# A change to a kernel

A Trainium2 kernel in raw Bass. Each change is traced through the code before it is run; then its result is given, and at the end why.

## The inputs

The reference program's inputs, by name, type and shape:

~~~text
L0_attn_emb: float32 [4, 1024, 128]
L0_attn_Wa_w: float32 [8, 128, 128]
L0_attn_Wa_b: float32 [8, 128]
L0_attn_Wb_w: float32 [8, 128, 128]
L0_attn_Wb_b: float32 [8, 128]
L0_attn_C_w: float32 [8, 128, 128]
L0_attn_C_b: float32 [8, 128]
L0_attn_D_w: float32 [128, 128]
L0_attn_D_b: float32 [128]
L0_attn_Wout_w: float32 [128, 128]
L0_attn_Wout_b: float32 [128]
L0_attn_hn_g: float32 [8, 128]
L0_attn_hn_b: float32 [8, 128]
L0_attn_head_w: float32 [8]
L0_attn_ffn1_w: float32 [512, 128]
L0_attn_ffn1_b: float32 [512]
L0_attn_ffn2_w: float32 [128, 512]
L0_attn_ffn2_b: float32 [128]
L0_attn_proj_w: float32 [128, 128]
L0_attn_proj_b: float32 [128]
L0_attn_norm_g: float32 [128]
L0_attn_norm_b: float32 [128]
L0_ffn_Wfc_s: float32 [128, 512]
L0_ffn_bfc_s: float32 [512]
L0_ffn_Wproj_s: float32 [512, 128]
L0_ffn_bproj_s: float32 [128]
L0_ffn_Wr: float32 [128, 8]
L0_ffn_Wfc: float32 [8, 128, 512]
L0_ffn_bfc: float32 [8, 512]
L0_ffn_Wproj: float32 [8, 512, 128]
L0_ffn_bproj: float32 [8, 128]
L1_attn_Wq: float32 [128, 128]
L1_attn_bq: float32 [128]
L1_attn_Wk: float32 [128, 128]
L1_attn_bk: float32 [128]
L1_attn_Wv: float32 [128, 128]
L1_attn_bv: float32 [128]
L1_attn_Wo: float32 [128, 128]
L1_attn_bo: float32 [128]
L1_ffn_W1: float32 [512, 128]
L1_ffn_b1: float32 [512]
L1_ffn_W2: float32 [128, 512]
L1_ffn_b2: float32 [128]
~~~

## The kernel

This version passes the check below. Parts that the changes do not touch are left out, as marked.

~~~python
from contextlib import ExitStack
import concourse.bass as bass
from concourse import mybir
F32 = mybir.dt.float32
F32R = mybir.dt.float32r
F16 = mybir.dt.float16
U32 = mybir.dt.uint32
I32 = mybir.dt.int32
ACT = mybir.ActivationFunctionType
ALU = mybir.AluOpType
AX_X = mybir.AxisListType.X
P = 128
# ... lines 13 to 42 left out
def macaron_kernel(nc, t):
# ... lines 44 to 47 left out
    TW = TB * P
# ... lines 49 to 52 left out
    HC = t["w_mlp"].shape[2] // (2 * P)
    NH = t["wa"].shape[1]
# ... lines 55 to 63 left out
    SLOTS = [s for q in range(4) for s in (3 * q, 3 * q + 1, 3 * q + 2, FULL + q)] + list(range(12, FULL)) + list(range(FULL + 4, LISTED))
# ... lines 65 to 69 left out
    with ExitStack() as ctx:
# ... lines 71 to 74 left out
        bank = [ctx.enter_context(nc.psum_tensor(f"bank{n}", [P, TW], F32)) for n in range(8)]
# ... lines 76 to 101 left out
        hn_g, hn_b, f1b, f2b, bq, b1, b2, nb = col(NH), col(NH), col(HC), col(1), col(1), col(HC), col(1), col(1)
# ... lines 103 to 120 left out
        before = sb("before", [P, P])
# ... lines 122 to 133 left out
        hid_lo = sb("hid_lo", [P, 2 * HC, TW], F32R)
# ... lines 135 to 226 left out
        moe_totals = dict(
# ... lines 228 to 230 left out
            table_ready=2, stores_known=1, taken=LISTED, x_hi_ready=LISTED, x_lo_ready=LISTED, up_done=STEPS, gelu_done=STEPS, lo_done=LISTED * HC,
# ... lines 232 to 292 left out
        def normalize_for_route(dve, s, i):
            dve.wait_ge(*s.at("rstd_ready", i + 1))
            for n in range(i * TB, (i + 1) * TB):
                ins = nc.vector.tensor_scalar(xn_all[:, n], X[:, n], mv_all[:, n, 0:1], rstd_all[:, n:n + 1], ALU.subtract, ALU.mult)
# ... lines 297 to 311 left out
        def moe_pe(pe, s, first, turn_next):
# ... lines 313 to 344 left out
            def down(n):
# ... lines 346 to 356 left out
                pe.wait_ge(*s.at("lo_done", n - SHARED + 1))
                nc.tensor.matmul(out[:, 0:width(j)], w_dn(j, 0, c), hid_hi[:, q, 0:width(j)], start=(c == 0), stop=False)
                nc.tensor.matmul(out[:, 0:width(j)], w_dn(j, 1, c), hid_hi[:, q, 0:width(j)], start=False, stop=False)
                nc.tensor.matmul(out[:, 0:width(j)], w_dn(j, 0, c), hid_lo[:, q, 0:width(j)], start=False, stop=(c == HC - 1)).then_inc(s["down_done"], 1)
# ... lines 361 to 404 left out
        def moe_act(act, s, first, parts_next, normalize_next):
# ... lines 406 to 410 left out
            def evict_shared(k):
# ... lines 412 to 414 left out
                nc.scalar.activation(y_f[k % 2], bank[3 + k % 2][:], ACT.Identity, bias=b_dn[:, 0:1]).then_inc(s["tiles_out"], 1)
# ... lines 416 to 420 left out
            def gelu(n):
# ... lines 422 to 428 left out
                if SHARED + HC <= n < LISTS_END + HC:
                    act.wait_ge(*s.at("lo_done", n - SHARED - HC + 1))
                if SHARED + RING <= n < LISTS_END:
                    act.wait_ge(*s.at("down_done", n - RING + 1))
                bias = b_up[:, c:c + 1] if j is None else b_up_of[:, SLOTS[j], c:c + 1]
                w = TW if j is None else width(j)
                if j is not None and not hi_by_dve(n):
                    nc.scalar.activation(hid_hi[:, n % RING, 0:w], bank[up_bank(n)][:, 0:w], ACT.Gelu_apprx_tanh, bias=bias)
                nc.scalar.activation(hid[:, n % HC, 0:w], bank[up_bank(n)][:, 0:w], ACT.Gelu_apprx_tanh, bias=bias).then_inc(s["gelu_done"], 1)
# ... lines 438 to 518 left out
        def moe_fetch_first(pool, s, ring):
            for i, half in ((0, 0), (0, 1), (1, 0)):
                if (i, half) == (0, 1):
                    pool.wait_ge(*s.at("up_done", LISTS_END - 1))
                if (i, half) == (1, 0):
                    pool.wait_ge(*s.at("down_done", LISTS_END))
                for n in range(half * TB, half * TB + TB):
# ... lines 526 to 548 left out
        def moe_dve(dve, steps, s, first, sums_next, rest_next):
            v = nc.vector
            def route():
# ... lines 552 to 566 left out
                v.tensor_tensor(lead[:], top[:, 0], top[:, 1], ALU.subtract).then_inc(s["lead_ready"], 1)
            def find_spots():
# ... lines 569 to 574 left out
                steps.done(v.tensor_tensor(base, upto, newly, ALU.subtract))
# ... lines 576 to 583 left out
                steps.done(v.tensor_tensor(begins[:], ends[:], pairs[:], ALU.subtract))
# ... lines 585 to 589 left out
                steps.link(v.tensor_tensor(single_off[:], single_ends[:], singles[:], ALU.subtract))
# ... lines 591 to 594 left out
                steps.done(v.tensor_tensor(single_off[:], single_off[:], pairs_end[:], ALU.subtract))
# ... lines 596 to 622 left out
            def keep_rows():
# ... lines 624 to 627 left out
                steps.link(v.scalar_tensor_tensor(row_f[:], marks, float(TOKENS // 2), row_over[:], ALU.add, ALU.subtract))
                steps.link(v.tensor_tensor(row_f[:], row_f[:], row_free[:], ALU.add))
                v.tensor_copy(list_row[:], row_f[:]).then_inc(s["rows_ready"], 1)
            def find_experts():
# ... lines 632 to 638 left out
                steps.link(v.tensor_tensor(tab_f[:, 0:HALVES], tab_f[:, 0:HALVES], expert_of[:, FULL:], ALU.subtract))
# ... lines 640 to 676 left out
            def split_weights(m):
                dve.wait_ge(w_hi_ready, m + 1)
                dst = wr[:, m % WRING]
                v.tensor_tensor(dst[:, :, 1], halves(stage[:, m % 2]), dst[:, :, 0].bitcast(F32), ALU.subtract).then_inc(w_lo_ready, 1)
            def rest_of_x(j):
# ... lines 682 to 684 left out
                v.tensor_tensor(xl[:, j % 2, 0:width(j)], bank[7][:, 0:width(j)], xh[:, j % 2, 0:width(j)].bitcast(F32), ALU.subtract)\
                    .then_inc(s["x_lo_ready"], 1)
            def split_hidden(n):
# ... lines 688 to 691 left out
                v.tensor_tensor(hid_lo[:, q, 0:w], hid[:, n % HC, 0:w], hid_hi[:, q, 0:w].bitcast(F32), ALU.subtract).then_inc(s["lo_done"], 1)
# ... lines 693 to 818 left out
        t_r = sb("t_r", [P, 2, HC * P], F32R)
# ... lines 820 to 832 left out
        def setup_dve_at(dve, steps, piece):
# ... lines 834 to 849 left out
            if piece in (2, 3):
                q = piece - 2
                dve.wait_ge(setup_pe, 2 + q)
                half = wz[:, 4 * q:4 * q + 4].rearrange("p h e -> p (h e)")
                v.tensor_tensor(half, half, bank[6][:], ALU.subtract).then_inc(setup_dve, 1)
# ... lines 855 to 862 left out
            if piece == 5:
# ... lines 864 to 869 left out
                v.scalar_tensor_tensor(t_r[:, 0], t1[:], thr[:, 0:1], tern[:], ALU.is_gt, ALU.subtract)
                steps.link(v.scalar_tensor_tensor(t_r[:, 1], flat2, thr[:, 1:2], scratch, ALU.is_gt, ALU.subtract))
# ... lines 872 to 896 left out
        wa_parts, wb_parts = ([as_heads(h[:, q:q + 2]) for h in (hid_hi, hid_lo)] for q in (0, 2))
        dw_parts = [h[:, 4, 0:P] for h in (hid_hi, hid_lo)]
# ... lines 899 to 901 left out
        def mix_sems():
            return {k: sem(f"mix_{k}") for k in (
# ... lines 904 to 906 left out
                "f1_in", "f1_out", "f2_in", "hT_ready", "y_in", "tile_done")}
# ... lines 908 to 925 left out
        def mix_pe(pe, s, after):
# ... lines 927 to 940 left out
            def project_head(q):
# ... lines 942 to 944 left out
                for k, w in enumerate((wa_parts, wb_parts)):
                    if q > 0:
                        pe.wait_ge(s["ab_out"], 2 * q - 1 + k)
                    project(bank[k], [half[:, h] for half in w], i % 2).then_inc(s["ab_in"], 1)
# ... lines 949 to 995 left out
            def y_of(i):
# ... lines 997 to 999 left out
                by_token(1, hT, proj).then_inc(s["y_in"], 1)
# ... lines 1001 to 1043 left out
        def mix_normalize(act, s, i):
# ... lines 1045 to 1047 left out
            for b in range(TB):
                ins = nc.scalar.activation(xn[:, b], X[:, i * TB + b], ACT.Identity, bias=shift_x[:, b:b + 1],
                                           scale=rstd[:, b:b + 1])
            ins.then_inc(s["xn_ready"], 1)
        def mix_act(act, s, after):
# ... lines 1053 to 1060 left out
            def keep_head(q):
# ... lines 1062 to 1065 left out
                nc.scalar.activation(a_sb[:, q % 2], bank[0][:], ACT.Tanh, bias=ba[:, h:h + 1]).then_inc(s["ab_out"], 1)
                act.wait_ge(s["ab_in"], 2 * q + 2)
                nc.scalar.activation(b_sb[:, q % 2], bank[1][:], ACT.Identity, bias=bb[:, h:h + 1]).then_inc(s["ab_out"], 1)
            def keep_dx(i):
# ... lines 1070 to 1072 left out
                nc.scalar.activation(dx[i % 2], bank[6][:], ACT.Identity, bias=db).then_inc(s["dx_ready"], 1)
# ... lines 1074 to 1081 left out
            def normalize_z(i):
# ... lines 1083 to 1085 left out
                for b in range(TB):
                    ins = nc.scalar.activation(u[:, b], z[i % 2][:, b], ACT.Identity, bias=z_shift[:, b:b + 1],
                                               scale=z_rstd[:, b:b + 1])
                ins.then_inc(s["un_ready"], 1)
            def keep_u(i):
# ... lines 1091 to 1093 left out
                nc.scalar.activation(uT[:], bank[6][:], ACT.Identity, bias=nb).then_inc(s["uT_ready"], 1)
            def gelu(i, n):
                for c in (2 * n, 2 * n + 1):
# ... lines 1097 to 1099 left out
                    nc.scalar.activation(gelu_sb[:, c], bank[7 - c % 2][:], ACT.Gelu, bias=f1b[:, c:c + 1]).then_inc(s["f1_out"], 1)
# ... lines 1101 to 1201 left out
        def mix_rest_of_x(dve, s, i):
            dve.wait_ge(s["x_hi_ready"], i + 1)
            nc.vector.tensor_tensor(xl[:, i % 2], bank[7][:], xh[:, i % 2].bitcast(F32), ALU.subtract).then_inc(s["x_lo_ready"], 1)
        def mix_low_parts(dve, s):
            dve.wait_ge(s["rstd_ready"], 1)
            dve.wait_ge(s["w_hi_ready"], 3)
            for w, parts in ((wa[:], wa_parts), (wb[:], wb_parts), (dw, dw_parts)):
                nc.vector.tensor_tensor(parts[1], w, parts[0].bitcast(F32), ALU.subtract).then_inc(s["w_lo_ready"], 1)
        def mix_dve(dve, steps, s, moe, after):
# ... lines 1211 to 1242 left out
            def h_of(i):
                dve.wait_ge(s["f2_in"], i + 1)
                if i > 0:
                    dve.wait_ge(s["y_in"], i)
# ... lines 1247 to 1261 left out
            def add_to_x(i):
                dve.wait_ge(s["y_in"], i + 1)
# ... lines 1264 to 1266 left out
            rows_at = (zrow[:], projb_row)
            v.tensor_tensor(mix_sign, ident[:, 1:2].broadcast_to([P, P]), ident[:, 0:1].broadcast_to([P, P]), ALU.subtract)
            for k in range(2):
                ins = v.tensor_copy(mix_hi[:, k], rows_at[k])
            steps.link(ins)
            for k in range(2):
                ins = v.scalar_tensor_tensor(mix_rows[:, k].rearrange("r (b e) -> r b e", e=P),
                                             rows_at[k].unsqueeze(1).broadcast_to([P, TB, P]), ident[:, 1:2],
                                             mix_hi[:, k].bitcast(F32).unsqueeze(1).broadcast_to([P, TB, P]), ALU.mult, ALU.subtract)
            ins.then_inc(s["rows_ready"], 1)
            all_stored(dve, moe)
            for n in range(MIX_SLOTS):
                phase = n % NH
                tile, before_it, two_before = mix_tiles(n)
                add_at = 1 if n < NH else 0
                if phase in (add_at, add_at + 1) and n // NH + 1 < TILES:
                    mix_combine(dve, steps, moe, tile + 1, phase - add_at)
                if phase == H_AT and two_before is not None:
                    h_of(two_before)
                if phase == ADD_X and two_before is not None:
                    add_to_x(two_before)
                if phase == REST_X and n // NH + 1 < TILES:
                    mix_rest_of_x(dve, s, tile + 1)
                if 0 <= n - 1 < HEADS:
                    o_of_head(n - 1)
                    carry_head(n - 1)
                if n < HEADS:
                    scan_head(n)
                if 0 <= n - 2 < HEADS:
                    head_stats(n - 2)
                if phase == add_at + 1 and n // NH + 1 < TILES:
                    mix_x_stats(dve, steps, s, tile + 1)
                if phase == 3 and before_it is not None:
                    find_z_stats(before_it)
                if phase == UN and before_it is not None:
                    u_of(before_it)
                if n == max(NORMS_AHEAD):
                    dve.wait_ge(s["p_in"], HEADS)
                for i in NORMS_AHEAD.get(n, ()):
                    normalize_for_route(dve, after, i)
                for i in STATS_AHEAD.get(n, ()):
                    find_stats(dve, steps, after, i)
            dve.wait_ge(s["tile_done"], TILES)
            dve.sem_inc(phase_done, 1)
        CHUNKS = BLOCKS
        PER_BATCH = SEQ // P
        HALF = LH * HD * HD // 2
        assert HALF == TW and TB == 4
        ADD_ROWS, STATS_1, TURN_1, UP_1, DOWN_1, BACK_1, TURN_LA, VK, QS, CHUNK_0 = range(10)
        KEEP_Y, OUT, NORM_3, TURN_3, UP_3, DOWN_3, BACK_3 = range(CHUNK_0 + TB, CHUNK_0 + TB + 7)
        BEATS = TB * (TILES - 1) + BACK_3 + 1
        def tile_at(beat, lag):
            i, rest = divmod(beat - lag, TB)
            return i if rest == 0 and 0 <= i < TILES else None
        def chunk_at(beat):
            g = beat - CHUNK_0
            return g if 0 <= g < CHUNKS else None
        def fills(beat):
            return beat < CHUNK_0
        def parts_at(beat):
            if beat < CHUNK_0 - 4:
                return []
            if beat == CHUNK_0 - 4:
                return range(TOP * TB, 2 * TOP * TB)
            first = {CHUNK_0 - 3: 0, CHUNK_0 - 2: 0, CHUNK_0 - 1: 2, CHUNK_0: 4, CHUNK_0 + 1: 4}
            at = 2 * TOP * TB + sum(n for b, n in first.items() if b < beat) + 2 * max(0, beat - CHUNK_0 - 2)
            return [n for n in range(at, at + first.get(beat, 2)) if n < TOP * TB * (TILES - 1)]
        kv = [w[:].rearrange("p (h a) e -> p h (a e)", h=2) for w in (wa, wb)]
        tri, same_head = wz[:, 0], wz[:, 1]
        la_tok = [[spare[:, 4 * m + k].rearrange("p (b e) -> p b e", b=TB) for k in range(3)] for m in range(2)]
        qT = [spare[:, 4 * m + 3] for m in range(2)]
        qz = gate_b
        y_tok = part[:].rearrange("p (b e) -> p b e", b=TB)
        yT_la = acc
        state = u[:, 0:2]
        bias_rows = hid_hi[:, 0:4]
        bias_hi = hid_hi[:, 4]
        bias_sign = hid_hi[:, 5, 0:P]
        ln_stat, ln_mv, ln_ve, ln_rstd3, ln_shift = ([sb(f"{k}_{n}", shape) for n in range(3)] for k, shape in (
            ("l1_stats", [P, TB, 6]), ("l1_mv", [P, TB, 2]), ("l1_ve", [P, TB]), ("l1_rstd", [P, TB]), ("l1_shift", [P, TB])))
# ... lines 1347 to 1353 stand in the diff
        ff_turn_bank, ff_down_bank, ff_back_bank = [7, None, 5], [7, None, 6], [4, None, 6]
        def l1_sems():
            ln = ("stats_ready", "rstd_ready", "xn_ready", "xn_turned")
            ff = ("x_hi", "x_lo", "up_in", "up_out", "down_in", "down_out", "back_in", "tile_done")
            s = {k: [sem(f"l1_{k}_{n}") for n in range(3)] for k in ln}
# ... lines 1359 to 1365 stand in the diff
        def l1_take(pe, s, i, n, out):
            pe.wait_ge(s["xn_ready"][n], i + 1)
            turn(pe, out, lambda b: ln_xn[n][:, b]).then_inc(s["xn_turned"][n], 1)
        def l1_pe(pe, s):
            def ff_turn(i, n):
                if n == 0 and i > 0:
                    pe.wait_ge(s["down_out"][0], i)
                if n == 2 and i + 3 < TILES:
                    pe.wait_ge(s["up_out"][0], (i + 3) * HC + HC)
                l1_take(pe, s, i, n, bank[ff_turn_bank[n]])
            def ff_up(i, n, beside=None):
                pe.wait_ge(s["x_lo"][n], i + 1)
                for c in range(HC):
                    if beside is not None and c >= 2:
                        project(beside, (V, K)[c - 2])
                    out = bank[ff_up_bank[n][c % 2]]
                    if c == 1 and n == 0 and i == 0:
                        pe.wait_ge(phase_done, 3)
                    if c == 1 and n == 0 and i >= 3:
                        pe.wait_ge(s["la_done"], i - 2)
                    if c == 1 and n == 2 and i + 2 < TILES:
                        pe.wait_ge(s["proj_out"], 4 * (i + 2) + QT + 1)
                    if c == 1 and n == 2 and i > 0:
                        pe.wait_ge(s["tile_done"][2], i)
                    if c >= 2:
                        pe.wait_ge(s["up_out"][n], i * HC + c - 1)
                    nc.tensor.matmul(out[:], t_r[:, 0, c * P:(c + 1) * P], ff_hi[n], start=True, stop=False)
                    nc.tensor.matmul(out[:], t_r[:, 0, c * P:(c + 1) * P], ff_lo[n], start=False, stop=True)\
# ... lines 1394 to 1410 stand in the diff
            def ff_back(i, n):
                if n == 0 and i > 0:
                    pe.wait_ge(s["proj_out"], 4 * (i - 1) + Q + 1)
                pe.wait_ge(s["down_out"][n], i + 1)
                turn(pe, bank[ff_back_bank[n]], lambda b: blk(ff_yT[n], b)).then_inc(s["back_in"][n], 1)
            def by_token(out, w, row, src):
                nc.tensor.matmul(out[:], bias_sign, bias_rows[:, row], start=True, stop=False, skip_group_check=True)
                for b in range(TB):
                    ins = nc.tensor.matmul(blk(out, b), blk(src, b), w, start=False, stop=(b == TB - 1), skip_group_check=True)
                return ins
            def project(i, k):
                out = bank[(4, 6)[k % 2]]
                if k == V:
                    pe.wait_ge(s["xT_ready"], i + 1)
                if k == K and i >= 3:
                    pe.wait_ge(s["tile_done"][2], i - 2)
                if k in (Q, QT):
                    pe.wait_ge(s["proj_out"], 4 * i + k - 1)
                if k == QT:
                    nc.tensor.matmul(out[:], wq_, xT, start=True, stop=True).then_inc(s["proj_in"], 1)
                else:
                    by_token(out, (wv, wk, wq_)[k], (2, 1, 0)[k], xT).then_inc(s["proj_in"], 1)
            def sums(g):
                for h in range(2):
                    pe.wait_ge(s["kv_ready"], 2 * g + h + 1)
                    if g > 0:
                        pe.wait_ge(s["z_used"], 2 * (g - 1) + h + 1)
                    nc.tensor.matmul(bank[h][:], tri, kv[g % 2][:, h], start=True, stop=True).then_inc(s["z_in"], 1)
            def add_to_state(g):
                n, m, b = g % PER_BATCH, g // TB % 2, g % TB
                if n == PER_BATCH - 1:
                    return
                if g > 0:
                    pe.wait_ge(s["s_out"], states_before(g))
                nc.tensor.matmul(bank[2][:, 0:P], la_tok[m][K][:, b], la_tok[m][V][:, b], start=(n == 0), stop=(n == PER_BATCH - 2),
                                 skip_group_check=True).then_inc(s["s_in"], 1)
            def turn_y(g):
                i, b, n = g // TB, g % TB, g % PER_BATCH
                if b == 0 and i > 0:
                    pe.wait_ge(s["yT_out"], i)
                if n > 0:
                    pe.wait_ge(s["s_out"], states_before(g))
                    nc.tensor.matmul(blk(bank[3], b), state[:, (states_before(g) - 1) % 2], blk(qT[i % 2], b), start=True, stop=False,
                                     skip_group_check=True)
                pe.wait_ge(s["y_ready"], g + 1)
                nc.tensor.matmul(blk(bank[3], b), y_tok[:, b], ident[:], start=(n == 0), stop=True,
                                 skip_group_check=True).then_inc(s["y_in"], 1)
            def out(i):
                pe.wait_ge(s["yT_out"], i + 1)
                if i > 0:
                    pe.wait_ge(s["up_out"][2], (i - 1) * HC + 3)
                by_token(bank[5], wo, 3, yT_la).then_inc(s["o_in"], 1)
            for beat in range(BEATS):
                if beat == TURN_LA:
                    pe.wait_ge(s["consts"], 2)
                    pe.wait_ge(s["rows_ready"], 1)
                g = chunk_at(beat)
                here = lambda lag: tile_at(beat, lag)
                turned = chunk_at(beat - 1)
                if fills(beat):
                    if here(TURN_LA) is not None:
                        l1_take(pe, s, here(TURN_LA), 1, bank[4])
                        project(here(TURN_LA), V)
                        project(here(TURN_LA), K)
                    if here(BACK_1) is not None:
                        ff_back(here(BACK_1), 0)
                    if here(QS) is not None:
                        project(here(QS), Q)
                        sums(0)
                        project(here(QS), QT)
                    if here(UP_1) is not None:
                        ff_up(here(UP_1), 0)
                    if here(DOWN_1) is not None:
                        ff_down(here(DOWN_1), 0)
                    if here(TURN_1) not in (None, 0):
                        ff_turn(here(TURN_1), 0)
                    continue
                if g is not None and g > 0:
                    sums(g)
                if here(OUT) is not None:
                    out(here(OUT))
                if here(BACK_3) is not None:
                    ff_back(here(BACK_3), 2)
                if turned is not None:
                    turn_y(turned)
                if g is not None:
                    add_to_state(g)
                if here(BACK_1) is not None:
                    ff_back(here(BACK_1), 0)
                if here(TURN_3) is not None:
                    ff_turn(here(TURN_3), 2)
                if here(QS) is not None:
                    project(here(QS), Q)
                    project(here(QS), QT)
                if here(UP_1) is not None:
                    ff_up(here(UP_1), 0, here(VK))
                elif here(VK) is not None:
                    project(here(VK), V)
                    project(here(VK), K)
                if here(UP_3) is not None:
                    ff_up(here(UP_3), 2)
                if here(DOWN_3) is not None:
                    ff_down(here(DOWN_3), 2)
                if here(DOWN_1) is not None:
                    ff_down(here(DOWN_1), 0)
                if here(TURN_1) not in (None, 0):
                    ff_turn(here(TURN_1), 0)
                if here(TURN_LA) is not None:
                    l1_take(pe, s, here(TURN_LA), 1, bank[4])
        def l1_normalize(act, s, i, n):
            act.wait_ge(s["rstd_ready"][n], i + 1)
            if i > 0:
                act.wait_ge(s["xn_turned"][n], i)
            for b in range(TB):
                ins = nc.scalar.activation(ln_xn[n][:, b], X[:, i * TB + b], ACT.Identity, bias=ln_shift[n][:, b:b + 1],
                                           scale=ln_rstd3[n][:, b:b + 1])
            ins.then_inc(s["xn_ready"][n], 1)
        def l1_act(act, s, moe):
            def keep_x(i, n):
                act.wait_ge(s["xn_turned"][n], i + 1)
                if n == 1:
                    nc.scalar.copy(xT, bank[4][:]).then_inc(s["xT_ready"], 1)
                else:
                    nc.scalar.copy(ff_hi[n], bank[ff_turn_bank[n]][:]).then_inc(s["x_hi"][n], 1)
            def relu(i, n):
                if i > 0:
# ... lines 1537 to 1544 stand in the diff
                act.wait_ge(s["down_in"][n], i + 1)
                if i > 0:
                    act.wait_ge(s["back_in"][n], i)
                nc.scalar.activation(ff_yT[n], bank[ff_down_bank[n]][:], ACT.Identity, bias=b2).then_inc(s["down_out"][n], 1)
            def keep_projection(i, k):
                act.wait_ge(s["proj_in"], 4 * i + k + 1)
                src = bank[(4, 6)[k % 2]][:]
                if k == QT:
                    nc.scalar.activation(qT[i % 2], src, ACT.Identity, bias=bq).then_inc(s["proj_out"], 1)
                else:
                    nc.scalar.copy(la_tok[i % 2][k].rearrange("p b e -> p (b e)"), src).then_inc(s["proj_out"], 1)
            def keep_y(i):
                act.wait_ge(s["y_in"], (i + 1) * TB)
                if i > 0:
                    act.wait_ge(s["o_in"], i)
                nc.scalar.copy(yT_la[:], bank[3][:]).then_inc(s["yT_out"], 1)
            for beat in range(BEATS):
                here = lambda lag: tile_at(beat, lag)
                if beat == VK:
                    all_stored(act, moe)
                if fills(beat):
                    if here(TURN_LA) is not None:
                        l1_normalize(act, s, here(TURN_LA), 1)
                        keep_x(here(TURN_LA), 1)
                    if here(VK) is not None:
                        keep_projection(here(VK), V)
                        keep_projection(here(VK), K)
                    if here(QS) is not None:
                        keep_projection(here(QS), Q)
                        keep_projection(here(QS), QT)
                    if here(UP_1) is not None:
                        relu(here(UP_1), 0)
                    if here(DOWN_1) is not None:
                        keep_down(here(DOWN_1), 0)
                    if here(TURN_1) is not None:
                        if here(TURN_1) > 0:
                            l1_normalize(act, s, here(TURN_1), 0)
                        keep_x(here(TURN_1), 0)
                    continue
                if here(KEEP_Y) is not None:
                    keep_y(here(KEEP_Y))
                if here(TURN_1) not in (None, 0):
                    l1_normalize(act, s, here(TURN_1), 0)
                if here(TURN_LA) is not None:
                    l1_normalize(act, s, here(TURN_LA), 1)
                if here(NORM_3) is not None:
                    l1_normalize(act, s, here(NORM_3), 2)
                if here(TURN_3) is not None:
                    keep_x(here(TURN_3), 2)
                if here(QS) is not None:
                    keep_projection(here(QS), Q)
                    keep_projection(here(QS), QT)
                if here(UP_1) is not None:
                    relu(here(UP_1), 0)
                if here(UP_3) is not None:
                    relu(here(UP_3), 2)
                if here(DOWN_3) is not None:
                    keep_down(here(DOWN_3), 2)
                if here(DOWN_1) is not None:
                    keep_down(here(DOWN_1), 0)
                if here(TURN_1) is not None:
                    keep_x(here(TURN_1), 0)
                if here(TURN_LA) is not None:
                    keep_x(here(TURN_LA), 1)
                if here(VK) is not None:
                    keep_projection(here(VK), V)
                    keep_projection(here(VK), K)
        def l1_pool(pool, steps, s, moe):
            g = nc.gpsimd
            def consts():
                g.memset(tri, 1.0)
                steps.link(g.memset(same_head, 1.0))
                g.affine_select(tri, tri, [[1, P]], ALU.is_ge, 0.0, base=0, channel_multiplier=-1).then_inc(s["consts"], 1)
                sh = same_head.rearrange("n (h d) -> n h d", d=HD)
                steps.link(g.affine_select(sh, sh, [[-HD, LH], [0, HD]], ALU.is_ge, 0.0, base=0, channel_multiplier=1))
                g.affine_select(sh, sh, [[HD, LH], [0, HD]], ALU.is_ge, 0.0, base=HD - 1, channel_multiplier=-1).then_inc(s["consts"], 1)
            def root(i, n):
                pool.wait_ge(s["stats_ready"][n], i + 1)
                steps.link(g.tensor_scalar(ln_ve[n][:], ln_mv[n][:, :, 1], EPS, None, ALU.add))
                if i > 0:
                    pool.wait_ge(s["xn_ready"][n], i)
                steps.link(g.tensor_tensor(ln_rstd3[n][:], ln_ve[n][:], neg_half[:, 0:TB], ALU.pow))
                steps.link(g.tensor_tensor(ln_shift[n][:], ln_mv[n][:, :, 0], ln_rstd3[n][:], ALU.mult))
                g.tensor_scalar(ln_shift[n][:], ln_shift[n][:], -1.0, None, ALU.mult).then_inc(s["rstd_ready"][n], 1)
            def products(c):
                i, b = c // TB, c % TB
                if b == 0:
                    pool.wait_ge(s["proj_out"], 4 * i + K + 1)
                for h in range(2):
                    if c >= 2:
                        pool.wait_ge(s["z_in"], 2 * (c - 2) + h + 1)
                    heads = slice(h * HALF // HD, (h + 1) * HALF // HD)
                    by_head = [P, LH // 2, HD, HD]
                    v_of = la_tok[i % 2][V][:, b, heads].rearrange("t (h p) -> t h p", p=HD).unsqueeze(3).broadcast_to(by_head)
                    k_of = la_tok[i % 2][K][:, b, heads].rearrange("t (h n) -> t h n", n=HD).unsqueeze(2).broadcast_to(by_head)
                    g.tensor_tensor(kv[c % 2][:, h].rearrange("t (h p n) -> t h p n", p=HD, n=HD), v_of, k_of, ALU.mult)\
                        .then_inc(s["kv_ready"], 1)
            consts()
            moe_fetch_first(pool, moe, FETCHED_WIDE)
            for beat in range(BEATS):
                here = lambda lag: tile_at(beat, lag)
                if chunk_at(beat + 1) is not None:
                    products(chunk_at(beat + 1))
                if not fills(beat) and here(OUT) is None:
                    for n in parts_at(beat):
                        moe_fetch(pool, moe, 1 + n // (TOP * TB), n % (TOP * TB), FETCHED_WIDE)
                if here(STATS_1) not in (None, 0, 1):
                    root(here(STATS_1), 0)
                if here(BACK_1) is not None:
                    root(here(BACK_1), 1)
                if here(STATS_1) in (0, 1):
                    root(here(STATS_1), 0)
                if fills(beat):
                    for n in parts_at(beat):
                        moe_fetch(pool, moe, 1 + n // (TOP * TB), n % (TOP * TB), FETCHED_WIDE)
                if here(OUT) is not None:
                    root(here(OUT), 2)
                    for n in parts_at(beat):
                        moe_fetch(pool, moe, 1 + n // (TOP * TB), n % (TOP * TB), FETCHED_WIDE)
                if beat == STATS_1:
                    for n in range(TB, TOP * TB):
                        moe_fetch(pool, moe, 1, n, FETCHED_WIDE)
        def l1_stats(dve, steps, s, i, n):
            if i > 0:
                dve.wait_ge(s["rstd_ready"][n], i)
            for b in range(TB):
                ins = nc.vector.bn_stats(ln_stat[n][:, b], X[:, i * TB + b])
            steps.link(ins)
            for b in range(TB):
                ins = nc.vector.bn_aggr(ln_mv[n][:, b], ln_stat[n][:, b])
            ins.then_inc(s["stats_ready"][n], 1)
        def l1_rest_of_x(dve, s, i, n):
            dve.wait_ge(s["x_hi"][n], i + 1)
# ... lines 1678 to 1688 stand in the diff
                v.scalar_tensor_tensor(tile, bank[ff_back_bank[n]][:], 0.5, tile, ALU.mult, ALU.add).then_inc(s["tile_done"][n], 1)
                dve.wait_ge(s["tile_done"][n], i + 1)
            def read_out(g):
                i, b = g // TB, g % TB
                if g >= TB:
                    dve.wait_ge(s["y_in"], g - TB + 1)
                dve.wait_ge(s["proj_out"], 4 * i + Q + 1)
                if g > 0:
                    dve.wait_ge(s["y_ready"], g)
                by_head = [P, LH // 2, HD, HD]
                for h in range(2):
                    heads = slice(h * HALF // HD, (h + 1) * HALF // HD)
                    q_of = la_tok[i % 2][Q][:, b, heads].rearrange("t (h n) -> t h n", n=HD).unsqueeze(2).broadcast_to(by_head)
                    z_of = bank[h][:].rearrange("t (h p n) -> t h p n", p=HD, n=HD)
                    dve.wait_ge(s["z_in"], 2 * g + h + 1)
                    v.tensor_tensor(qz[:, h].rearrange("t (h p n) -> t h p n", p=HD, n=HD), z_of, q_of, ALU.mult)\
                        .then_inc(s["z_used"], 1)
                dve.wait_ge(s["z_used"], 2 * g + 2)
                v.tensor_reduce(y_tok[:, b].rearrange("t (h f) -> t h f", h=2), qz[:].rearrange("t h (f n) -> t h f n", n=HD),
                                AX_X, ALU.add).then_inc(s["y_ready"], 1)
            def keep_state(g):
                if g % PER_BATCH == PER_BATCH - 1:
                    return
                n = states_before(g)
                dve.wait_ge(s["s_in"], n + 1)
                v.tensor_tensor(state[:, n % 2], bank[2][:, 0:P], same_head, ALU.mult).then_inc(s["s_out"], 1)
            def add_tile(i):
                dve.wait_ge(s["o_in"], i + 1)
                tile = X[:, i * TB:(i + 1) * TB].rearrange("p b e -> p (b e)")
                v.tensor_tensor(tile, bank[5][:], tile, ALU.add).then_inc(s["la_done"], 1)
                dve.wait_ge(s["la_done"], i + 1)
            def keep_biases():
                rows4 = rows[:, 4 * P:8 * P].rearrange("r (k e) -> r k e", e=P)
                hi4 = bias_hi.rearrange("r (k e) -> r k e", e=P)
                steps.link(v.tensor_copy(bias_hi, rows[:, 4 * P:8 * P]))
                v.tensor_tensor(bias_sign, ident[:, 1:2].broadcast_to([P, P]), ident[:, 0:1].broadcast_to([P, P]), ALU.subtract)
                for k in range(4):
                    ins = v.scalar_tensor_tensor(bias_rows[:, k].rearrange("r (b e) -> r b e", e=P),
                                                 rows4[:, k:k + 1].broadcast_to([P, TB, P]), ident[:, 1:2],
                                                 hi4[:, k:k + 1].bitcast(F32).broadcast_to([P, TB, P]), ALU.mult, ALU.subtract)
                ins.then_inc(s["rows_ready"], 1)
            for beat in range(BEATS):
                g = chunk_at(beat)
                here = lambda lag: tile_at(beat, lag)
                if beat == CHUNK_0:
                    dve.wait_ge(s["consts"], 2)
                if g is not None:
                    read_out(g)
                    keep_state(g)
                if here(BACK_1) is not None:
                    ff_add(here(BACK_1), 0)
                    l1_stats(dve, steps, s, here(BACK_1), 1)
                    if fills(beat):
                        moe_combine(dve, steps, moe, 1, FETCHED_WIDE)
                if here(STATS_1) == 1:
                    l1_stats(dve, steps, s, 1, 0)
                if beat == STATS_1:
                    keep_biases()
                if here(OUT) is not None:
                    add_tile(here(OUT))
                    l1_stats(dve, steps, s, here(OUT), 2)
                if here(TURN_1) not in (None, 0):
# ... lines 1751 to 1758 stand in the diff
                    moe_combine(dve, steps, moe, here(ADD_ROWS), FETCHED_WIDE)
                    l1_stats(dve, steps, s, here(ADD_ROWS), 0)
        def l1_sp(sp, s):
            x_out = t["out"].rearrange("(n p) d -> p n d", p=P)
            for i in range(TILES):
                sp.wait_ge(s["tile_done"][2], i + 1)
                sp.dma_start(x_out[:, i * TB:(i + 1) * TB], X[:, i * TB:(i + 1) * TB]).then_inc(stored, 16)
            sp.wait_ge(stored, 16 * TILES)
        moe_s = [Signals(moe_sems, moe_totals, run) for run in range(2)]
        mix_s = [mix_sems()]
        l1_s = l1_sems()
        block = ctx.enter_context(nc.Block())
        CONSTS_FIRST, CONSTS = 9, 18
        @block.sync
        def _(sp):
            x_in = t["x"].rearrange("(n p) d -> p n d", p=P)
            def load_raw(e):
                if e >= 2:
                    sp.wait_ge(w_lo_ready, e - 1)
                sp.dma_start(stage[:, e % 2], t["w_mlp"][e + 1]).then_inc(raw_in[e % 2], 16)
            def store_parts(e):
                sp.wait_ge(w_lo_ready, e + 1)
                for h in range(2):
                    sp.dma_start(wq[e, h], wr[:, e % WRING, h].rearrange("p l n -> p (l n)").bitcast(F32))\
                        .then_inc(wq_stored[e % WRING], 16)
            sp.dma_start(X[:, 0:TB], x_in[:, 0:TB]).then_inc(x_dma[0], 16)
            sp.dma_start(cols[:], t["cols"]).then_inc(cols_dma, 16)
            sp.dma_start(X[:, TB:4 * TB], x_in[:, TB:4 * TB]).then_inc(x_dma[1], 16)
            sp.dma_start(X[:, 4 * TB:BLOCKS], x_in[:, 4 * TB:]).then_inc(x_dma[2], 16)
            sp.dma_start(w_shared[:].rearrange("p h n -> p (h n)"), t["w_mlp"][0]).then_inc(shared_in, 16)
            load_raw(0)
            load_raw(1)
            sp.dma_start(rows[:], t["rows"].partition_broadcast(P)).then_inc(early_dma, 16)
            for dst, name in early_loads:
                sp.dma_start(dst[:], t[name]).then_inc(early_dma, 16)
            for i in range(TILES):
                store_xn(sp, moe_s[0], i)
            for e in range(2, EXPERTS):
                load_raw(e)
                store_parts(e - 2)
            store_parts(EXPERTS - 2)
            store_parts(EXPERTS - 1)
            for dst, name in late_loads:
                sp.dma_start(dst[:], t[name]).then_inc(c_dma, 16)
            sp.dma_start(ys[FILLED_FROM:], t["x"][0:LIST_ROWS - FILLED_FROM]).then_inc(ys_filled, 16)
            sp.wait_ge(ys_filled, 16)
            moe_sp(sp, moe_s[0], True)
            moe_sp(sp, moe_s[1], False)
            l1_sp(sp, l1_s)
        @block.gpsimd
        def _(pool):
            steps = Steps(pool, pool_steps_sem, waits_apart)
            g = nc.gpsimd
            g.memset(neg_half[:], -0.5).then_inc(const_ready, 1)
            steps.link(g.memset(ident[:], 0.0))
            g.affine_select(ident[:], ident[:], [[-1, P]], ALU.not_equal, 1.0, base=0, channel_multiplier=1).then_inc(const_ready, 1)
            g.iota(falling[:], [[-1, EXPERTS]], base=EXPERTS, channel_multiplier=0,
                   allow_small_or_imprecise_dtypes=True).then_inc(const_ready, 1)
            g.iota(expert_no[:], [[1, EXPERTS]], base=0, channel_multiplier=0,
                   allow_small_or_imprecise_dtypes=True).then_inc(const_ready, 1)
            g.iota(column_no[:], [[1, P]], base=0, channel_multiplier=0,
                   allow_small_or_imprecise_dtypes=True).then_inc(const_ready, 1)
            g.iota(token_no[:, 0:BLOCKS // 2], [[P, BLOCKS // 2]], base=-TOKENS // 2, channel_multiplier=1,
                   allow_small_or_imprecise_dtypes=True).then_inc(const_ready, 1)
            g.memset(ones[:], 1.0 / P).then_inc(const_ready, 1)
            g.memset(every[:], 1.0).then_inc(const_ready, 1)
            pool.wait_ge(const_ready, 8)
            g.affine_select(before[:], every[:], [[1, P]], ALU.is_ge, 0.0, base=-1, channel_multiplier=-1).then_inc(const_ready, 1)
            moe_pool(pool, steps, moe_s[0], True)
            mix_pool(pool, steps, mix_s[0], moe_s[0], moe_s[1])
            pool.wait_ge(phase_done, 2)
            moe_pool(pool, steps, moe_s[1], False)
            l1_pool(pool, steps, l1_s, moe_s[1])
        @block.tensor
        def _(pe):
            pe.wait_ge(const_ready, CONSTS_FIRST)
            pe.wait_ge(cols_dma, 16)
            moe_pe(pe, moe_s[0], True, lambda: mix_take(pe, mix_s[0], 0))
            pe.wait_ge(c_dma, LATE)
            mix_pe(pe, mix_s[0], moe_s[1])
# ... lines 1839 to 1873 left out
def kernel(**inputs):
# ... lines 1875 to 1878 left out
    HC, W = a["L0_ffn_Wfc_s"].shape[1] // P, P
# ... lines 1880 to 1882 left out
    cols = [
        mlps(ffn("bfc_s"), ffn("bfc")).reshape(-1, P), mlps(ffn("bproj_s"), ffn("bproj")), ffn("Wr").T,
        att("Wa_b"), att("Wb_b"), att("C_b"), att("D_b")[None], att("hn_g"), att("hn_b"),
        att("ffn1_b").reshape(HC, P), att("ffn2_b")[None], la("bq")[None], tf("b1").reshape(HC, P), tf("b2")[None], att("norm_b")[None]]
# ... lines 1887 to 1906 left out
~~~

## The check

Each version is built for the chip and then run in the instruction-level simulator with its race detector on. The run must end, and the outputs must be finite and agree with the reference within bounds. A version can fail by a data race, a semaphore race, a deadlock, NaN or inf, wrong values, a read of memory that it has not written, or a refusal by the build. The simulator fills memory that was never written with NaN and refuses most reads of bytes that still belong to an earlier tile.

## Change 1, to the kernel above

~~~diff
--- before.py
+++ after.py
@@ -1347,7 +1347,6 @@
         ln_xn = [xn[:]] + [w[:].rearrange("p (b e) -> p b e", b=TB) for w in (t1, tern)]
         cw_halves = cw[:].rearrange("p (h a) e -> p h (a e)", h=2)
         ff_hid = [[hid[:, c] for c in range(HC)], None, [cw_halves[:, 0], cw_halves[:, 1], f1[:], f2[:].rearrange("p c e -> p (c e)")]]
-        hid_parts = [hid_lo[:, 0:HC], hid_lo[:, HC:2 * HC]]
         ff_yT = [got[:, 0, 0].rearrange("p b e -> p (b e)"), None, got[:, 0, 1].rearrange("p b e -> p (b e)")]
         ff_hi, ff_lo = [xh[:, 0], None, xh[:, 1]], [xl[:, 0], None, xl[:, 1]]
         ff_up_bank = [(7, 5), None, (5, 6)]
@@ -1359,7 +1358,7 @@
             s |= {k: [sem(f"l1_{k}_0"), None, sem(f"l1_{k}_2")] for k in ff}
             return s | {k: sem(f"la_{k}") for k in (
                 "consts", "rows_ready", "xT_ready", "proj_in", "proj_out", "kv_ready", "z_in", "z_used", "y_ready", "s_in", "s_out",
-                "y_in", "yT_out", "o_in", "lo_done", "la_done")}
+                "y_in", "yT_out", "o_in", "la_done")}
         V, K, Q, QT = range(4)
         def states_before(g):
             return g // PER_BATCH * (PER_BATCH - 1) + min(g % PER_BATCH, PER_BATCH - 1)
@@ -1394,17 +1393,8 @@
                         .then_inc(s["up_in"][n], 1)
             def ff_down(i, n):
                 out = bank[ff_down_bank[n]]
-                if n == 0:
-                    pe.wait_ge(s["up_out"][0], i * HC + 3)
-                    for c in range(HC):
-                        pe.wait_ge(s["lo_done"], i * HC + c + 1)
-                        for k, half in enumerate(hid_parts):
-                            ins = nc.tensor.matmul(out[:], t_r[:, 1, c * P:(c + 1) * P], half[:, c], start=(c == 0 and k == 0),
-                                                   stop=(c == HC - 1 and k == 1))
-                    ins.then_inc(s["down_in"][n], 1)
-                    return
-                pe.wait_ge(s["up_out"][n], (i + 1) * HC)
                 for c in range(HC):
+                    pe.wait_ge(s["up_out"][n], i * HC + (HC if n == 2 else max(c + 1, 3)))
                     ins = nc.tensor.matmul(out[:], t_r[:, 1, c * P:(c + 1) * P].bitcast(F32), ff_hid[n][c], start=(c == 0),
                                            stop=(c == HC - 1))
                 ins.then_inc(s["down_in"][n], 1)
@@ -1537,8 +1527,6 @@
                     act.wait_ge(s["down_in"][n], i)
                 for c in range(HC):
                     act.wait_ge(s["up_in"][n], i * HC + c + 1)
-                    if n == 0:
-                        nc.scalar.activation(hid_parts[0][:, c], bank[ff_up_bank[n][c % 2]][:], ACT.Relu, bias=b1[:, c:c + 1])
                     nc.scalar.activation(ff_hid[n][c], bank[ff_up_bank[n][c % 2]][:], ACT.Relu, bias=b1[:, c:c + 1])\
                         .then_inc(s["up_out"][n], 1)
             def keep_down(i, n):
@@ -1678,11 +1666,6 @@
             nc.vector.tensor_tensor(ff_lo[n], bank[ff_turn_bank[n]][:], ff_hi[n].bitcast(F32), ALU.subtract).then_inc(s["x_lo"][n], 1)
         def l1_dve(dve, steps, s, moe):
             v = nc.vector
-            def rest_of_hidden(i):
-                for c in range(HC):
-                    dve.wait_ge(s["up_out"][0], i * HC + c + 1)
-                    v.tensor_tensor(hid_parts[1][:, c], ff_hid[0][c], hid_parts[0][:, c].bitcast(F32), ALU.subtract)\
-                        .then_inc(s["lo_done"], 1)
             def ff_add(i, n):
                 dve.wait_ge(s["back_in"][n], i + 1)
                 tile = X[:, i * TB:(i + 1) * TB].rearrange("p b e -> p (b e)")
@@ -1751,8 +1734,6 @@
                     l1_rest_of_x(dve, s, here(TURN_1), 0)
                 if here(BACK_3) is not None:
                     ff_add(here(BACK_3), 2)
-                if here(UP_1) is not None:
-                    rest_of_hidden(here(UP_1))
                 if here(TURN_3) is not None:
                     l1_rest_of_x(dve, s, here(TURN_3), 2)
                 if here(ADD_ROWS) not in (None, 0, 1):
~~~

### Trace

1. The diff, hunk by hunk.
   - The `hid_parts` views of `hid_lo` go.
   - The semaphore `la_lo_done` goes from `l1_sems`.
   - `ff_down(i, 0)` loses its branch: the waits on `lo_done`, the F32R matmuls on the two halves and the early `return`. Both n=0 and n=2 now run one loop: a wait on `up_out[n]`, then a matmul of `t_r[:, 1]` bitcast to F32 with `ff_hid[n][c]` into `ff_down_bank[n]` (bank 7 or 6).
   - `relu` loses the activation into `hid_parts[0]`.
   - `rest_of_hidden` on the Vector queue goes, with its waits on `up_out[0]` and its `lo_done` increments.
   - Its call at `UP_1` goes.

2. Leftover names. The printed L1 users of `hid_parts` were `ff_down`, `relu` and `rest_of_hidden`, and all three lose it. `s["lo_done"]` in L1 was read only by `ff_down` and incremented only by `rest_of_hidden`. The `lo_done` of `moe_pe`, `moe_act` and `moe_dve` belongs to the MoE `Signals`. No wait remains without an increment.

3. HC and the new thresholds. `project(beside, (V, K)[c - 2])` runs for c from 2, and `ff_hid[2]` lists four items, so HC is 4. For n=0 the threshold is `i*4 + max(c + 1, 3)`. For i=0 that gives 3, 3, 3, 4; for i=1 it gives 7, 7, 7, 8; for the last tile it gives 4(TILES-1)+3 three times, then 4·TILES. For n=2 it is `i*4 + 4` at every c, equal to the old single wait. `relu` increments `up_out[n]` once per c, now on the only activation left in that loop body, so every value is reached.

4. Can the first down matmul overwrite bank 7 while the Scalar engine still reads it? `ff_up_bank[0]` is (7, 5): c=0 and c=2 fill bank 7, c=1 and c=3 fill bank 5. The last read of bank 7 is relu c=2, whose completion makes `up_out[0]` equal i*4+3. The down matmul at c=0 has `start=True` and waits for exactly 3. The reader of c=3 is on bank 5, so waiting for 3 rather than 4 is enough. The `max(c + 1, 3)` is what closes this.

5. Is each operand written before its read? Down c reads `hid[:, c]`. For c=0, 1 and 2 count 3 covers the write; c=3 waits for 4. The increment sits on the activation that writes `ff_hid[n][c]`, so it stands for completion of that write.

6. Is `hid[:, c]` overwritten while a matmul reads it? At i>0 `relu` begins with `act.wait_ge(s["down_in"][n], i)`. `down_in` is incremented by the last down matmul, and the Trainium skill's TensorE page states that matmuls complete in program order, so all four reads are done. Formerly the Vector engine read `hid` too, with `lo_done` carrying that into `down_in`; the reader is gone. At i=0 the write to `hid` was already there behind `up_in` and `x_lo`, and neither wait moves.

7. Operand legality. `hid` is the F32 source from which `hid_hi.bitcast(F32)` is subtracted, and `hid[:, n % HC, 0:w]` gives it the shape [P, HC, TW], so `hid[:, c]` is [P, 512]: one bank of F32 output. The stationary `t_r[:, 1, c*P:(c+1)*P].bitcast(F32)` is the operand n=2 already uses, with F32 moving data. The line creating `hid` is left out; the uses fit F32 only. All four matmuls form one group in one bank, with `start` at c=0 and `stop` at c=3, and no other matmul is issued between them.

8. Values. `t_r[:, 1]` comes from an `is_gt` comparison minus `scratch`, and n=2 multiplies the same bytes as F32. The old product was weights times (high + low) of hidden; the new one is weights times the whole F32 hidden. No term is lost or doubled, and `keep_down` still adds `b2` once.

9. Which orders rested on the removed Vector-to-PE edge? First, `keep_down(i, 0)` writes `ff_yT[0]`, which lies in `got[:, 0, 0]`, and its `down_in` used to follow Vector work through beat 3 for tile 0. On the Vector queue beats 0 to 3 hold `keep_biases` and tile 1's `l1_rest_of_x` is later still; `moe_combine` of tile 1 comes at `BACK_1`, beat 5, after `ff_add` waits `back_in`. None of those early beats reads `got`. Tile 0's combine is in unprinted code, but tile 0's stats and its `x_lo[0]` come from the combined rows, and `ff_up` waits `x_lo[0] >= 1` and `phase_done >= 3`. For i>0 `back_in` guards the rewrite.

10. Second, `la_tok[i % 2]` is rewritten at beats 4i+7 and 4i+8, while `read_out` of tile i-2 ends at beat 4i+4. The old edge at beat 4i+4 covered only Vector work through 4i+3, so it did not protect the last chunk. `turn_y` does: at beat 4i+5 PE waits `y_ready >= g + 1`, before it issues the projections of tile i.

11. Third, bank 5. `l1_rest_of_x(·, 2)` reads it after `ff_turn(i, 2)`, which waits `up_out[0] >= (i + 3)*HC + HC`; that wait stays. `ff_up(·, 2)` at `UP_3` waits `x_lo[2]` a beat later, before the next `UP_1` writes bank 5. `out(i)` writing bank 5 follows the down loop, whose c=3 wait of 4 covers relu c=3. `la_done` still guards `add_tile`'s read for i>=3.

12. The Vector queue loses waits on `up_out[0]`, so it may run ahead. Its next write to `xl[:, 0]` waits `x_hi[0] >= i + 2`; that follows `xn_turned[0]`, raised by a PE turn issued after tile i's `ff_up` matmuls, so the old `ff_lo` has been read. Bank 7 in that turn is guarded by `down_out[0] >= i`. `ff_add` waits `back_in`. `l1_stats` waits `rstd_ready`. `read_out` waits `y_in`, `proj_out` and `z_in`. Each stands by itself.

13. Deadlock. PE now waits on Scalar alone where it waited on Scalar and Vector; relu c=3 needs `up_in`, issued in `ff_up` a beat earlier. Within `ff_up`, c=2 waits `up_out` count 1 and c=3 count 2, neither on the down product. The change removes edges and adds none that points forward.

14. Weighing. No certain fault appears. The riskiest new access is the PE read of `hid[:, c]` paired with the overwrite of bank 7, closed by `max(c + 1, 3)` on one side and `down_in` in `relu` on the other. What remains open is unprinted: the dtype of `hid` and the place of tile 0's combine. The forecast is a pass.

Verdict before the run: it passes the check (chance of passing: 90 in 100).

### Result

The version passed the check. It also gave the right result on a Trainium2 chip.

## Why change 1 passed

A near version failed with a data race:

~~~text
PsumBankConflict: PSUM bank conflict (core 0): PE WRITE(bank6) and the earlier Activation READ(bank6) both use PSUM bank 6, partitions 0-31, and nothing orders them: the earlier instruction is Activation instruction #1067 and engine PE is only synchronized with Activation instructions through #1066.
Prior Instruction I-12205 : ACT Activation wait:S[l1_up_in_2]>=4 out=[dt.float32@f2_sb_set:[[512, 128], [1, 512]]] in=[dt.float32@bank6_set:[[512, 128], [1, 512]], dt.float32@cols_sb_set+103:[[106, 128], [1, 1]], 1, 0] func=ActivationFunctionType.Relu  update:S[l1_up_out_2]++1
[cut]
~~~

From that version to this one:

~~~diff
--- before.py
+++ after.py
@@ -1395,5 +1395,5 @@
                 out = bank[ff_down_bank[n]]
                 for c in range(HC):
-                    pe.wait_ge(s["up_out"][n], max(i * HC + c + 1, i * HC + 3))
+                    pe.wait_ge(s["up_out"][n], i * HC + (HC if n == 2 else max(c + 1, 3)))
                     ins = nc.tensor.matmul(out[:], t_r[:, 1, c * P:(c + 1) * P].bitcast(F32), ff_hid[n][c], start=(c == 0),
                                            stop=(c == HC - 1))
~~~

The easiest break is the first down matmul, `start=True`, overwriting a bank that the Scalar engine's relu still reads. The rule comes from the Trainium skill's PSUM page: two engines on one bank and quadrant at once collide, so the wait must cover the last relu read of the output bank.

For n=0, `ff_up_bank` is (7, 5) and the down bank is 7. The last relu read of bank 7 is c=2, so `max(c + 1, 3)` suffices. For n=2, the banks are (5, 6) and the down bank is 6. The last read of bank 6 is c=3, so all four increments are needed, which `HC if n == 2` demands.

The near version used `max(i * HC + c + 1, i * HC + 3)` for both. Its message names a PE write of bank6 against a Relu that waits `S[l1_up_in_2]>=4`, the c=3 relu of n=2. PE was synchronized only through #1066, while that relu is #1067: one increment short. The PE instruction is not named; it is likely the c=0 down matmul. The later c=3 wait comes after that write. In the kernel before change 1, `pe.wait_ge(s["up_out"][n], (i + 1) * HC)` protected n=2.

The trace in hindsight. One bound in step 12 is one short: where the write to `xl[:, 0]` waits `x_hi[0] >= i + 2`, the turn is that of tile i+1, and `ff_turn` then waits `down_out[0] >= i + 1`, not `i`; the code is safe there. Step 4 decided n=0: bank 7's last reader is c=2, count 3. Step 3 found the n=2 threshold "equal to the old single wait", which is correct, but no step traced why n=2 needs 4: bank 6 is both the c=3 relu input and the down output. The near version's fault was therefore excluded by an equality rather than by its cause. The other recounts in steps 10 to 13 hold, such as `read_out` of tile i-2 ending at beat 4i+4. Steps 7 and 9 rested partly on left-out lines, the type of `hid` and the place of tile 0's combine; the pass settles both doubts for this build, and the chip run gave the right result.

To carry over. When two pipelines with different bank tuples come to share one loop, find for each the last reader of the bank that the first `start=True` matmul overwrites, and check that its wait covers that reader's increment.
